# A change to a kernel

A Trainium2 kernel in raw Bass. Each change is traced through the code before it is run; then its result is given, and at the end why.

## The inputs

The reference program's inputs, by name, type and shape:

~~~text
x: float32 [50000, 256]
src: int32 [12500]
dst: int32 [12500]
edge_attr_64: float32 [12500, 64]
edge_weight: float32 [12500]
node_type_100: int32 [50000]
L0_gnn_W_qkv: float32 [768, 256]
L0_gnn_b_qkv: float32 [768]
L0_gnn_W_ff: float32 [256, 256]
L0_gnn_b_ff: float32 [256]
L1_gnn_embed_table: float32 [100, 256]
L1_gnn_W_dist: float32 [64, 256]
L1_gnn_b_dist: float32 [256]
L1_gnn_W_comb: float32 [512, 256]
L1_gnn_b_comb: float32 [256]
~~~

## The kernel

This version passes the check below. Parts that the changes do not touch are left out, as marked.

~~~python
from contextlib import ExitStack
import concourse.bass as bass
from concourse import mybir
import numpy as np
P = 128
ALU = mybir.AluOpType
ACT = mybir.ActivationFunctionType
AX = mybir.AxisListType
F32 = mybir.dt.float32
BF16 = mybir.dt.bfloat16
I32 = mybir.dt.int32
F32R = mybir.dt.float32r
EPS = 1e-5
FAR = 1.0e30
SKIP = float(1 << 20)
CUTOFF = 5.0
def after(eng, sem, count):
    if count > 0:
        eng.wait_ge(sem, count)
def build(nc, x, src, dst, attr, weight, ntype, w_qkv, b_qkv, w_ff, b_ff, table, w_dist, b_dist, w_comb, b_comb, out):
    N, D = x.shape
    E, RBF = attr.shape
    SPECIES = table.shape[0]
    DC = D // P
    HD = 32
    HPC = P // HD
    SCALE = float(1.0 / np.sqrt(HD))
    ROWS = 4
    STEP = P * ROWS
    SLOTS = 4
    G = -(-N // STEP)
    REST = N - (G - 1) * STEP
    REST_J = 3
    REST_P = REST // REST_J
    assert REST_P * REST_J == REST and REST_P % 16 == 0 and REST_P <= P and G % 2 == 0
    EB = 2 * P
    B = -(-E // EB)
    T = 2 * B
    FULL_T, REST_E = divmod(E, P)
    TL = 7
    NCH = T // TL
    CH = TL * P
    H8 = D // HD
    RC = NCH * H8
    assert NCH * TL == T and RC <= P
    CHUNKS = 10
    CHUNK = E // CHUNKS
    assert CHUNK * CHUNKS == E
    assert T == FULL_T + 1 and B % 2 == 1 and T <= P
    LEAD = 9
    AFTER = LEAD + B
    ctx = ExitStack()
    def sb(name, shape, dt=F32):
        return ctx.enter_context(nc.sbuf_tensor(name, shape, dt))
    def sem(name):
        return ctx.enter_context(nc.semaphore(name))
    def sems(name):
        return [sem(f"{name}{i}") for i in range(2)]
    ps = ctx.enter_context(nc.psum_tensor("ps", [P, 8, 512], F32))
    def bank(k):
        return ps[:, k, :].rearrange("p (c n) -> p c n", c=2)
    ident = sb("ident", [P, P])
# ... lines 63 to 71 left out
    w_mix = sb("w_mix", [P, DC, D])
    bc = sb("bc", [P, D])
    bc_mean = sb("bc_mean", [P, 1])
    bff_row = sb("bff_row", [P, D])
    bff_col = sb("bff_col", [P, DC])
    bqkv = sb("bqkv", [P, 3 * DC])
    raw = ExitStack()
    w_raw = raw.enter_context(nc.sbuf_tensor("w_raw", [P, 3 * DC + DC, D], F32))
    raw.close()
    z_lo = sb("z_lo", [P, 2, DC, ROWS * P], F32R)
    wff = sb("wff", [P, DC, D])
    wd = sb("wd", [RBF + 1, D])
    tab = sb("tab", [SPECIES, D])
    tab2 = sb("tab2", [SPECIES, 2, D], F32R)
    rows_i = sb("rows_i", [T, 3, P], I32)
    rows_f = sb("rows_f", [T, 4, P])
    cols = sb("cols", [P, 4, T])
    ct = sb("ct", [P, 4, T])
    ct_i = sb("ct_i", [P, T], I32)
    idx = sb("idx", [P, B, 6], I32)
# ... lines 92 to 105 left out
    zT = whole.enter_context(nc.sbuf_tensor("zT", [P, 2, DC, ROWS * P], F32))
    whole.close()
    z_hi = sb("z_hi", [P, 2, DC, ROWS * P], F32R)
    mix_hi, mix_lo = (sb(n, [P, DC, D], F32R) for n in ("mix_hi", "mix_lo"))
# ... lines 110 to 131 left out
    def so(name, shape, dt=F32):
        return sorting.enter_context(nc.sbuf_tensor(name, shape, dt))
# ... lines 134 to 146 left out
    def sx(name, shape, dt=F32):
        return softmax.enter_context(nc.sbuf_tensor(name, shape, dt))
# ... lines 149 to 152 left out
    def lp(name, shape, dt=F32):
        return last_pass.enter_context(nc.sbuf_tensor(name, shape, dt))
# ... lines 155 to 158 left out
    ev, num, zeT = (lp(n, [P, 2, 2, EB]) for n in ("ev", "num", "zeT"))
    agg = lp("agg", [P, 3, 2, EB])
    est = lp("est", [P, 2, 6])
    emv = lp("emv", [P, 2, 2])
    esd1, er1, ess, esd2, er2 = (lp(n, [P, 2]) for n in ("esd1", "er1", "ess", "esd2", "er2"))
    t2 = lp("t2", [P, 2, D])
    ye, oe = (lp(n, [P, 2, 2, D]) for n in ("ye", "oe"))
    ejunk = lp("ejunk", [P, 2, D])
    last_pass.close()
    xs, xd = (sb(n, [P, 2, 2, D]) for n in ("xs", "xd"))
    xs_hi, xs_lo, xd_hi, xd_lo = (sb(n, [P, 2, EB], F32R) for n in ("xs_hi", "xs_lo", "xd_hi", "xd_lo"))
    xdT, vT = (sb(n, [P, 2, 2, EB]) for n in ("xdT", "vT"))
    qr, kr = (sb(n, [P, 2, EB]) for n in ("qr", "kr"))
    prod = sb("prod", [P, 2 * D])
    rest = sb("rest", [P, 13 * D])
    s_w = sem("weights_landed")
    s_rows = sem("edge_rows_landed")
    s_pad = sem("pads_set")
    s_const = sem("constants_set")
    s_lane = sem("lane_ready")
    s_id = sem("ident_ready")
# ... lines 180 to 183 left out
    s_wtc = sem("weight_copied")
# ... lines 185 to 239 left out
    s_wlo = sem("weight_low_parts")
# ... lines 241 to 267 left out
    STEPS = ("flag0", "flag1", "flags", "running_maximum", "chunk_maximum", "flag_rows", "link0", "link1", "link2", "links", "far_links",
# ... lines 269 to 282 left out
    e_ev = sem("weighted_values_ready")
    e_num = sem("attention_sums_ready")
# ... lines 285 to 287 left out
    e_hot = sem("onehot_ready")
    e_embp = sem("embedding_product")
    e_emb = sem("embedding_copied")
    e_wdp = sem("filter_product")
    e_msg = sem("messages_ready")
    e_agg = sem("aggregate_ready")
    e_ffp = sem("ff_product")
    e_z = sem("edge_z_ready")
    e_zp = sem("edge_z_transposed")
    e_st = sem("edge_stats")
    e_mv = sem("edge_moments")
    e_s1 = sem("edge_std1")
    e_r1 = sem("edge_rstd1")
    e_mixp = sem("mix_product")
    e_aggp = sem("aggregate_product")
    e_t2 = sem("aggregate_term_copied")
    e_y = sem("edge_y_ready")
    e_ss = sem("edge_squares_summed")
    e_s2 = sem("edge_std2")
    e_r2 = sem("edge_rstd2")
    e_oe = sem("edge_output_ready")
    src_o = nc.dram_tensor("src_o", [E], I32).ap()
    dst_o = nc.dram_tensor("dst_o", [E], I32).ap()
    weight_o = nc.dram_tensor("weight_o", [E], F32).ap()
    attr_o = nc.dram_tensor("attr_o", [E, RBF], F32).ap()
    type_rows = nc.dram_tensor("type_rows", [T * P], F32).ap()
    xd_o = nc.dram_tensor("xd_o", [B, P, 2 * EB], F32).ap()
    v_o = nc.dram_tensor("v_o", [B, P, 2 * EB], F32).ap()
    a_o = nc.dram_tensor("a_o", [H8, T * P], F32).ap()
    same_o = nc.dram_tensor("same_o", [T * P], F32).ap()
# ... lines 318 to 324 left out
    def inside(g):
        return 0 <= g < G
    def size(g):
        return (REST_P, REST_J) if g == G - 1 else (P, ROWS)
    def half(g, j):
        return 2 + (2 * g + j // 2) % 3
    def split(g):
        return 2 if g == G - 1 else 3
    def within(b):
        return 0 <= b < B
    def in_parts(g):
        return within(g - LEAD)
    def lows(g):
        return DC * min(max(g - LEAD, 0), B)
    def flat(a):
        return a.rearrange("p c n -> p (c n)")
    def own(eng, passed):
        eng.sem_inc(passed, 1)
    A, AB, C = 5, slice(5, 7), 7
    @block.sync
    def _(sp):
        with nc.allow_non_contiguous_dma(reason="bias columns, once"):
# ... lines 347 to 360 left out
            for to, a in ((src_o, src), (dst_o, dst), (weight_o, weight)):
                sp.dma_start(to.rearrange("(a n) -> a n", n=CHUNK // 2), a.rearrange("(a n) -> a n", n=CHUNK // 2)).then_inc(o_copied, 16)
        def load(g):
            q = g % SLOTS
            sp.wait_ge(n_z, g - SLOTS + 1)
            sp.wait_ge(n_tp, 2 * (g - SLOTS + 1))
            if size(g) == (P, ROWS):
                sp.dma_start(xin[:, q, :], x_steps[g]).then_inc(n_x[q], 16)
            else:
                sp.dma_start(xin[0:REST_P, q, 0:REST_J * D], x_rest).then_inc(n_x[q], 16)
        def store(g):
            q = g % SLOTS
            sp.wait_ge(n_od, g + 1)
            sp.wait_ge(n_oa, g + 1)
            if size(g) == (P, ROWS):
                sp.dma_start(o_steps[g], on[:, q, :]).then_inc(n_out[q], 16)
            else:
                sp.dma_start(o_rest, on[0:REST_P, q, 0:REST_J * D]).then_inc(n_out[q], 16)
        def edge_rows(k, a):
            n = a.shape[0]
            full = n // P
            to = rows_f if k == 3 else rows_i
            sp.dma_start(to[0:full, k, :], a[0:full * P].rearrange("(t p) -> t p", p=P)).then_inc(s_rows, 16)
            sp.dma_start(to[full:full + 1, k, 0:n - full * P], a[full * P:n].rearrange("(t p) -> t p", t=1)).then_inc(s_rows, 16)
        def edge_weights():
            sp.dma_start(w_raw[:, 0:3 * DC, :], w_qkv.rearrange("(c p) n -> p c n", p=P)).then_inc(s_w, 16)
            sp.dma_start(w_raw[:, 3 * DC:, :], w_ff.rearrange("(c p) n -> p c n", p=P)).then_inc(s_w, 16)
            with nc.allow_non_contiguous_dma(reason="bias columns, once"):
                sp.dma_start(bqkv[:], b_qkv.rearrange("(c p) -> p c", p=P)).then_inc(s_w, 16)
            sp.dma_start(wd[0:RBF, :], w_dist).then_inc(s_w, 16)
            sp.dma_start(wd[RBF:RBF + 1, :], b_dist.rearrange("(a n) -> a n", a=1)).then_inc(s_w, 16)
            sp.dma_start(tab[:], table).then_inc(s_w, 16)
            sp.dma_start(b_raw[:, 0:2], b_qkv[0:2 * D].rearrange("(a k d) -> a k d", a=1, k=2).to_broadcast([P, 2, D])).then_inc(s_w, 16)
        def attributes():
            with sp.If(sp.value_load(unsorted[0:1, 0:1], min_val=0, max_val=E) < 2):
                sp.dma_start(attr_o, attr).then_inc(o_attr, 16)
        def row(a, lo, hi):
            return a[lo:hi].rearrange("(a n) -> a n", a=1)
        def chunk_load(t):
            if t == 0:
                sp.wait_ge(c_pad, 2)
                sp.dma_start(dch[0:H8, 1:CH + 2], row(dst_o, 0, CH + 1).to_broadcast([H8, CH + 1])).then_inc(c_dst, 16)
            elif t < NCH - 1:
                sp.dma_start(dch[H8 * t:H8 * (t + 1), :], row(dst_o, CH * t - 1, CH * (t + 1) + 1).to_broadcast([H8, CH + 2])).then_inc(c_dst, 16)
            else:
                n = E - (NCH - 1) * CH + 1
                sp.dma_start(dch[RC - H8:RC, 0:n], row(dst_o, E - n, E).to_broadcast([H8, n])).then_inc(c_dst, 16)
        def keep_values(b):
            par = b % 2
            sp.wait_ge(e_v, 2 * (b + 1))
            sp.dma_start(v_o[b], flat(vT[:, par])).then_inc(e_vo[par], 16)
        def keep_receivers(b):
            par = b % 2
            sp.wait_ge(e_xdc, b + 1)
            sp.dma_start(xd_o[b], flat(xdT[:, par])).then_inc(e_xdo[par], 16)
        def same_store(t):
            sp.wait_ge(c_mask, 1)
            sp.dma_start(row(same_o, CH * t, CH * (t + 1)), same_c[H8 * t:H8 * t + 1, :]).then_inc(c_same, 16)
        type_blocks = type_rows.rearrange("(b n) -> b n", n=EB)
        def type_load(n):
            par = n % 2
            after(sp, e_hot, n - 1)
            sp.dma_start(tybc[:, par, :], type_blocks[n:n + 1, :].to_broadcast([P, EB])).then_inc(e_tb[par], 16)
        def attribute_load(n):
            par = n % 2
            after(sp, e_atc, 3 * (n - 1))
            if n == B - 1:
                sp.dma_start(at[:, par, 0, :], attr_o[EB * n:EB * n + P, :]).then_inc(e_at[par], 16)
                sp.dma_start(at[0:REST_E, par, 1, :], attr_o[EB * n + P:E, :]).then_inc(e_at[par], 16)
            else:
                sp.dma_start(at[:, par, :, :], attr_blocks[n]).then_inc(e_at[par], 16)
        def value_load(n):
            par = n % 2
            after(sp, e_ev, n - 1)
            sp.dma_start(flat(v2[:, par]), v_o[n]).then_inc(l_ev[par], 16)
        def attention_load(n):
            par = n % 2
            after(sp, e_ev, n - 1)
            for q in range(HPC):
                sp.dma_start(abc[q * HD:(q + 1) * HD, par],
                             a_o[q:H8:HPC, EB * n:EB * (n + 1)].rearrange("(a c) n -> a c n", a=1).to_broadcast([HD, DC, EB])).then_inc(l_ev[par], 16)
        def same_load(n):
            par = n % 2
            after(sp, e_agg, 2 * (n - 1))
            sp.dma_start(sbc[:, par, :], row(same_o, EB * n, EB * (n + 1)).to_broadcast([P, EB])).then_inc(l_s[par], 16)
        def receiver_load(n):
            par = n % 2
            after(sp, e_z, 2 * (n - 1))
            sp.dma_start(flat(xd2[:, par]), xd_o[n]).then_inc(l_x[par], 16)
# ... lines 450 to 514 left out
    def _(pool):
# ... lines 516 to 528 left out
        def move(t, e0):
            own(pool, s_pool_passed)
            for to, a in ((m_rank, rank_i), (m_src, s_src), (m_dst, s_dst), (m_wgt, s_wgt)):
                pool.tensor_copy(to[:], a[:, t:t + 1] if isinstance(t, int) else a[:, bass.ds(t, 1)]).then_inc(q_col, 1)
            pool.dma_start(m_attr[:], attr[e0:e0 + P, :] if isinstance(t, int) else attr[bass.ds(e0, P), :]).then_inc(q_attr, 16)
            pool.wait_ge(q_col, 4 * (t + 1))
# ... lines 535 to 537 left out
            for to, a in ((src_o.rearrange("(n a) -> n a", a=1), m_src), (dst_o.rearrange("(n a) -> n a", a=1), m_dst),
                          (weight_o.rearrange("(n a) -> n a", a=1), m_wgt), (attr_o, m_attr)):
                pool.indirect_dma_start(to, bass.IndirectOffsetOnAxis(m_rank[:], 0), a[:], None,
                                        bounds_check=E - 1, oob_is_err=False).then_inc(q_out, 16)
            pool.wait_ge(q_out, 64 * (t + 1))
        pool.wait_ge(o_flag, 1)
        with pool.If(pool.value_load(unsorted[0:1, 0:1], min_val=0, max_val=E) > 1):
# ... lines 545 to 547 left out
            with nc.allow_non_contiguous_dma(reason="only where the receivers aren't in order"):
                for to, a in ((s_dst, dst), (s_src, src), (s_wgt, weight)):
                    pool.dma_start(to[:, 0:T - 1], a[0:(T - 1) * P].rearrange("(t p) -> p t", p=P)).then_inc(q_cols, 16)
                    pool.dma_start(to[:, T - 1:T], a[E - P:E].rearrange("(p a) -> p a", a=1)).then_inc(q_cols, 16)
            pool.wait_ge(q_base, 4)
            pool.dma_start(dst_chunk[:], dst[0:CHUNK].rearrange("(a n) -> a n", a=1).to_broadcast([P, CHUNK])).then_inc(q_chunk, 16)
# ... lines 554 to 564 left out
        def z_add(g):
            q = g % SLOTS
            np_, nj = size(g)
            pool.wait_ge(n_x[q], 16 * (g // SLOTS + 1))
            after(pool, n_st, g - 1)
            z = zin[0:np_, g % 2, 0:nj * D].rearrange("p (j d) -> p j d", j=nj)
            xx = xin[0:np_, q, 0:nj * D].rearrange("p (j d) -> p j d", j=nj)
            bb = bff_row[0:np_, :].rearrange("p (a d) -> p a d", a=1).to_broadcast([np_, nj, D])
            pool.tensor_tensor(z, xx, bb, ALU.add).then_inc(n_z, 1)
        def type_gather(t):
            pool.indirect_dma_start(ty[:, t, :], None, ntype_rows, bass.IndirectOffsetOnAxis(src_i[:, t:t + 1], 0)).then_inc(n_ty, 16)
        def gathers(n):
            par = n % 2
            after(pool, e_xdp, n - 1)
            for t in range(2):
                pool.indirect_dma_start(xd[:, par, t, :], None, x, bass.IndirectOffsetOnAxis(idx[:, n, 2 + t:3 + t], 0)).then_inc(e_g[par], 16)
            after(pool, e_xsp, n - 1)
            for t in range(2):
                pool.indirect_dma_start(xs[:, par, t, :], None, x, bass.IndirectOffsetOnAxis(idx[:, n, t:t + 1], 0)).then_inc(e_g[par], 16)
        def weigh(n):
            par = n % 2
            pool.wait_ge(l_ev[par], 80 * (n // 2 + 1))
            after(pool, e_num, 2 * (n - 1))
            after(pool, e_z, 2 * (n - 1))
            pool.tensor_tensor(ev[:, par], abc[:, par], v2[:, par], ALU.mult).then_inc(e_ev, 1)
        def scatter(n):
            par = n % 2
            pool.wait_ge(e_oe, 2 * (n + 1))
            for t in range(2):
                pool.indirect_dma_start(out, bass.IndirectOffsetOnAxis(idx[:, n, 4 + t:5 + t], 0), oe[:, par, t, :], None,
                                        bounds_check=N - 1, oob_is_err=False).then_inc(e_sc[par], 16)
        pool.iota(lane_i[:], [[0, 1]], base=0, channel_multiplier=1).then_inc(s_lane, 1)
        pool.wait_ge(s_w1, 16 * 4)
        for g in range(3):
            z_add(g)
# ... lines 600 to 635 left out
        pool.wait_ge(c_same, 16 * NCH)
        for i in range(-1, B + 4):
            if i == 4:
                for q in range(SLOTS):
                    pool.wait_ge(n_out[q], 16 * len(range(q, G, SLOTS)))
            if within(i - 4):
                scatter(i - 4)
            if within(i + 1):
                weigh(i + 1)
        for par in range(2):
            pool.wait_ge(e_sc[par], 32 * len(range(par, B, 2)))
    @block.tensor
    def _(pe):
        mm = pe.matmul
        pe.wait_ge(s_id, 1)
        pe.wait_ge(s_wchain, 7)
        for k in range(DC):
            last = mm(ps[:, 3, 0:D], ones_mean[:], wc[:, k, :], start=k == 0, stop=k == DC - 1)
        last.then_inc(s_cm, 1)
        def x_transposes(g):
            q = g % SLOTS
            np_, nj = size(g)
            pe.wait_ge(n_x[q], 16 * (g // SLOTS + 1))
            for c in range(DC):
                after(pe, n_tc, 2 * (g - 1) + c + 1)
                if in_parts(g - 1):
                    pe.wait_ge(n_zl, lows(g - 1) + c + 1)
                for j in range(nj):
                    last = pe.transpose(ps[:, c, j * P:j * P + np_], xin[0:np_, q, j * D + c * P:j * D + (c + 1) * P], ident[0:np_, 0:np_])
                last.then_inc(n_tp, 1)
# ... lines 666 to 685 left out
            last.then_inc(n_y, 1)
        def edge_columns():
            pe.wait_ge(s_ef, 1)
            for k in range(4):
                last = pe.transpose(ps[:, C, k * T:(k + 1) * T], rows_f[:, k, :], ident[0:T, 0:T])
            last.then_inc(s_ep, 1)
        def weight_transposes(k):
            pe.wait_ge(s_w, 16 * 7)
            after(pe, s_wtc, 3 * k)
            after(pe, s_wlo, 2 * k)
            for r in range(4 * DC):
                pe.transpose(ps[:, A + r // 4, (r % 4) * P:(r % 4 + 1) * P], w_raw[:, r, k * P:(k + 1) * P], ident[:]).then_inc(s_wtp, 1)
        def columns(n):
            par = n % 2
            pe.wait_ge(e_g[par], 64 * (n // 2 + 1))
            after(pe, e_prod, n)
            for c in range(DC):
                for t in range(2):
                    last = pe.transpose(bank(A)[:, c, t * P:(t + 1) * P], xd[:, par, t, c * P:(c + 1) * P], ident[:])
            last.then_inc(e_xdp, 1)
            after(pe, e_v, 2 * n)
            for c in range(DC):
                for t in range(2):
                    last = pe.transpose(bank(A + 1)[:, c, t * P:(t + 1) * P], xs[:, par, t, c * P:(c + 1) * P], ident[:])
            last.then_inc(e_xsp, 1)
        def edge_product(to, hi, lo, o):
            for t in range(2):
                e = t * P
                mm(to[:, t, :], ones_r[:], b_rows[:, o // D, :], start=True, stop=False)
                for k in range(DC):
                    mm(to[:, t, :], hi[:, k, e:e + P], w_hi[:, k, o:o + D], start=False, stop=False)
                    mm(to[:, t, :], hi[:, k, e:e + P], w_lo[:, k, o:o + D], start=False, stop=False)
                    last = mm(to[:, t, :], lo[:, k, e:e + P], w_hi[:, k, o:o + D], start=False, stop=k == DC - 1)
            return last
        def q_product(b):
            pe.wait_ge(e_xdh, b + 1)
            pe.wait_ge(e_xdl, b + 1)
            after(pe, e_q, b)
            edge_product(bank(C), xd_hi, xd_lo, 0).then_inc(e_qp, 1)
        def k_product(b):
            pe.wait_ge(e_xsh, b + 1)
            pe.wait_ge(e_xsl, b + 1)
            pe.wait_ge(e_xdc, b + 1)
            edge_product(bank(A), xs_hi, xs_lo, D).then_inc(e_kp, 1)
        def v_product(b):
            to = bank(A + 1)
            for c in range(2):
                o = 2 * D + c * P
                for k in range(DC):
                    mm(to[:, c, :], w_hi[:, k, o:o + P], xs_hi[:, k, :], start=k == 0, stop=False)
                    mm(to[:, c, :], w_hi[:, k, o:o + P], xs_lo[:, k, :], start=False, stop=False)
                    last = mm(to[:, c, :], w_lo[:, k, o:o + P], xs_hi[:, k, :], start=False, stop=k == DC - 1)
            last.then_inc(e_vp, 1)
        def score_chunks():
            pe.wait_ge(e_att, B)
            pe.wait_ge(e_prod, B)
            pe.wait_ge(e_v, 2 * B)
            for g in range(TL):
                last = pe.transpose(ps[0:RC, A + g // 4, (g % 4) * P:(g % 4 + 1) * P], att[:, g * RC:(g + 1) * RC], ident[:])
            last.then_inc(c_att, 1)
        def chunk_ends(n):
            pe.wait_ge(c_step, step[("flags", "flag_rows", "chunk_sum")[n]])
            if n == 0:
                pe.wait_ge(e_q, B)
            else:
                pe.wait_ge(c_step, step[("", "chunk_maximum", "maximum_columns")[n]])
            of = [flags[:, k:k + 1] for k in range(3)] if n == 0 else [seg_c[:, CH - 1:CH], seg_c[:, 0:1]]
            for k, col in enumerate(of):
                last = mm(ps[0:1, C, k * P:k * P + RC], col, ident[0:RC, 0:RC], start=True, stop=True)
            last.then_inc(c_edge, 1)
        def carry_columns(n):
            pe.wait_ge(c_step, step["sum_carries" if n else "maximum_carries"])
            for k in range(2):
                last = mm(ps[0:RC, C, 3 * P + k:3 * P + k + 1], cr[0:1, k, :], one_col[0:1, :], start=True, stop=True)
            last.then_inc(c_colp, 1)
        def type_transposes():
            pe.wait_ge(n_tf, 1)
            pe.wait_ge(c_step, step["difference"])
            pe.transpose(ps[0:T, A, 0:P], tyf[:], ident[:]).then_inc(s_tyt, 1)
        FF, ZP, MIX, AGG, AT, EMB, WD = (0, 1), 2, 3, 4, 5, 6, 7
        def ff(n):
            par = n % 2
            pe.wait_ge(e_num, 2 * (n + 1))
            after(pe, e_z, 2 * (n - 1))
            for c in range(2):
                for k in range(DC):
                    last = mm(bank(FF[par])[:, c, :], wff[:, k, c * P:(c + 1) * P], num[:, par, k, :], start=k == 0, stop=k == DC - 1)
            last.then_inc(e_ffp, 1)
        def z_rows(n):
            par = n % 2
            pe.wait_ge(e_z, 2 * (n + 1))
            after(pe, e_st, n)
            for t in range(2):
                for c in range(DC):
                    last = pe.transpose(bank(ZP)[:, t, c * P:(c + 1) * P], zeT[:, par, c, t * P:(t + 1) * P], ident[:])
            last.then_inc(e_zp, 1)
        def rows_product(to, cols_of, weights, bias):
            for t in range(2):
                if bias:
                    mm(to[:, t, :], ones_r[:], b_rows[:, 2, :], start=True, stop=False)
                for k in range(DC):
                    last = mm(to[:, t, :], cols_of[:, k, t * P:(t + 1) * P], weights[:, k, :], start=k == 0 and not bias, stop=k == DC - 1)
            return last
        def mix(n):
            after(pe, e_y, 2 * n)
            rows_product(bank(MIX), zeT[:, n % 2], w_mix, False).then_inc(e_mixp, 1)
        def aggregate(n):
            pe.wait_ge(e_agg, 2 * (n + 1))
            after(pe, e_t2, n)
            rows_product(bank(AGG), agg[:, n % 3], wc[:, DC:2 * DC, :], True).then_inc(e_aggp, 1)
        def attribute_columns(n):
            pe.wait_ge(e_atc, 3 * (n + 1))
            after(pe, e_atT, n)
            for t in range(2):
                last = pe.transpose(ps[0:RBF + 1, AT, t * P:(t + 1) * P], atc[:, t, :], ident[:])
            last.then_inc(e_atp, 1)
        def embedding(n):
            pe.wait_ge(e_hot, n + 1)
            after(pe, e_emb, n)
            for c in range(2):
                for k in range(2):
                    last = mm(bank(EMB)[:, c, :], tab2[:, k, c * P:(c + 1) * P], hot[0:SPECIES, :], start=k == 0, stop=k == 1)
            last.then_inc(e_embp, 1)
        def filters(n):
            pe.wait_ge(e_atT, n + 1)
            after(pe, e_msg, n)
            for c in range(2):
                last = mm(bank(WD)[:, c, :], wd[:, c * P:(c + 1) * P], atT[:], start=True, stop=True)
            last.then_inc(e_wdp, 1)
# ... lines 815 to 817 left out
        pe.wait_ge(s_hs, 5)
        mm(ps[0:1, 4, 0:1], descents[:], one_col[0:T, :], start=True, stop=True).then_inc(o_sum, 1)
        pe.wait_ge(s_wready, 2)
        pe.wait_ge(o_flag, 1)
        for g in range(G):
# ... lines 823 to 830 left out
                carry_columns(0)
            if g == AFTER + 16:
                chunk_ends(2)
            if g == AFTER + 18:
                carry_columns(1)
            if g == AFTER + 33:
                type_transposes()
            if b == 0:
                pe.wait_ge(s_wtc, 6)
                pe.wait_ge(s_wlo, 4)
                pe.wait_ge(s_brow, 2)
            if within(b):
                columns(b)
            z_product(g, 0)
            if inside(g + 1):
                x_transposes(g + 1)
            if g == 5:
                edge_columns()
            if g == 6 or g == 7:
# ... lines 850 to 878 left out
    def _(act):
        def zT_copy(g):
            for c in range(DC):
                act.wait_ge(n_tp, 2 * g + c + 1)
                after(act, n_y, 2 * (g - 1))
                to = z_hi if in_parts(g) else zT
                act.activation(to[:, g % 2, c, :], ps[:, c, :], ACT.Identity, bias=bff_col[:, c:c + 1]).then_inc(n_tc, 1)
        def std1(g):
            q = g % SLOTS
            np_, nj = size(g)
            act.wait_ge(n_mv, g + 1)
            after(act, n_r1, g - SLOTS + 1)
            act.activation(sd1[0:np_, q, 0:nj], mv[0:np_, q, 0:nj, 1], ACT.Sqrt, bias=eps_col[0:np_, :]).then_inc(n_s1, 1)
# ... lines 892 to 904 left out
        def final(g):
            q = g % SLOTS
            np_, nj = size(g)
            act.wait_ge(n_r2, g + 1)
            after(act, n_out[q], 16 * (g // SLOTS))
            for j in range(split(g)):
                last = act.activation(on[0:np_, q, j * D:(j + 1) * D], yn[0:np_, q, j * D:(j + 1) * D], ACT.Copy,
                                      scale=r2[0:np_, q, j:j + 1])
            last.then_inc(n_oa, 1)
        def weight_copies(k):
            act.wait_ge(s_wtp, 8 * k + 4)
            act.activation(w_hi[:, k, 0:2 * D], ps[:, A, :], ACT.Copy).then_inc(s_wtc, 1)
            act.wait_ge(s_wtp, 8 * k + 8)
            act.activation(w_hi[:, k, 2 * D:3 * D], ps[:, A + 1, 0:D], ACT.Copy).then_inc(s_wtc, 1)
            act.activation(wff[:, k, :], ps[:, A + 1, D:2 * D], ACT.Copy).then_inc(s_wtc, 1)
        def parts(n):
            par = n % 2
            act.wait_ge(e_xdp, n + 1)
            after(act, e_qp, n)
            act.activation(flat(xd_hi), ps[:, A, :], ACT.Copy).then_inc(e_xdh, 1)
            after(act, e_xdo[par], 16 * (n // 2))
            act.activation(flat(xdT[:, par]), ps[:, A, :], ACT.Copy).then_inc(e_xdc, 1)
            act.wait_ge(e_xsp, n + 1)
            after(act, e_vp, n)
            act.activation(flat(xs_hi), ps[:, A + 1, :], ACT.Copy).then_inc(e_xsh, 1)
        def q_copy(b):
            act.wait_ge(e_qp, b + 1)
            after(act, e_prod, b)
            act.activation(flat(qr), ps[:, C, :], ACT.Copy).then_inc(e_q, 1)
        def v_copy(b):
            par = b % 2
            act.wait_ge(e_vp, b + 1)
            after(act, e_vo[par], 16 * (b // 2))
            for c in range(2):
                act.activation(vT[:, par, c, :], bank(A + 1)[:, c, :], ACT.Identity, bias=bqkv[:, 4 + c:5 + c]).then_inc(e_v, 1)
        def scaled(n):
            par = n % 2
            act.wait_ge(e_at[par], 16 * (n // 2 + (2 if n == B - 1 else 1)))
            after(act, e_atp, n)
            for t in range(2):
                act.activation(atc[:, t, 0:RBF], at[:, par, t, :], ACT.Copy, scale=cut[:, n, t:t + 1]).then_inc(e_atc, 1)
            act.activation(atc[:, :, RBF], cut[:, n, 0:2], ACT.Copy).then_inc(e_atc, 1)
        def attribute_copy(n):
            act.wait_ge(e_atp, n + 1)
            after(act, e_wdp, n)
            act.activation(atT[:], ps[0:RBF + 1, 5, 0:EB], ACT.Copy).then_inc(e_atT, 1)
        def embedding_copy(n):
            act.wait_ge(e_embp, n + 1)
            after(act, e_msg, n)
            act.activation(flat(emb), ps[:, 6, :], ACT.Copy).then_inc(e_emb, 1)
        def edge_std1(n):
            act.wait_ge(e_mv, 2 * (n + 1))
            after(act, e_r1, n)
            act.activation(esd1[:], emv[:, :, 1], ACT.Sqrt, bias=eps_col[:]).then_inc(e_s1, 1)
        def agg_term(n):
            act.wait_ge(e_aggp, n + 1)
            after(act, e_y, 2 * n)
            act.activation(flat(t2), ps[:, 4, :], ACT.Copy).then_inc(e_t2, 1)
        def edge_squares(n):
            par = n % 2
            act.wait_ge(e_y, 2 * (n + 1))
            after(act, e_s2, n)
            for t in range(2):
                last = act.activation(ejunk[:, t, :], ye[:, par, t, :], ACT.Square, scale=float(D ** -0.5), accum_out=ess[:, t:t + 1])
            last.then_inc(e_ss, 1)
            act.wait_ge(e_ss, n + 1)
            after(act, e_r2, n)
            act.activation(esd2[:], ess[:], ACT.Sqrt, bias=eps_col[:]).then_inc(e_s2, 1)
        def edge_final(n):
            par = n % 2
            act.wait_ge(e_r2, n + 1)
            after(act, e_sc[par], 32 * (n // 2))
            for t in range(2):
                act.activation(oe[:, par, t, :], ye[:, par, t, :], ACT.Copy, scale=er2[:, t:t + 1]).then_inc(e_oe, 1)
        act.wait_ge(s_w1, 16 * 4)
        zT_copy(0)
        std1(0)
        for g in range(G):
# ... lines 983 to 998 left out
            if g == 3:
                act.wait_ge(s_wready, 2)
                for k in range(DC):
                    act.activation(mix_hi[:, k, :], w_mix[:, k, :], ACT.Copy).then_inc(s_mix, 1)
            if within(b):
                q_copy(b)
# ... lines 1005 to 1008 left out
            if g == AFTER + 33:
                act.wait_ge(s_tyt, 1)
                act.activation(ty_rows[:], ps[0:T, A, 0:P], ACT.Copy).then_inc(s_tyc, 1)
        squares(G - 1)
        final(G - 2)
        final(G - 1)
        act.wait_ge(c_out, 16)
        act.wait_ge(c_same, 16 * NCH)
        scaled(0)
        for i in range(-1, B + 3):
            if within(i + 1):
                attribute_copy(i + 1)
            if within(i + 2):
                scaled(i + 2)
            if within(i - 3):
                edge_final(i - 3)
            if within(i - 2):
                edge_std1(i - 2)
                agg_term(i - 2)
            if within(i + 1):
                embedding_copy(i + 1)
            if within(i - 2):
                edge_squares(i - 2)
    @block.vector
    def _(dve):
        dve.memset(half_pi[:], float(np.pi) / 2).then_inc(s_hs, 1)
# ... lines 1035 to 1050 left out
        for c in range(2 * DC):
            dve.tensor_scalar(wc[:, c, :], wc[:, c, :], wc_mean[:, c:c + 1], None, ALU.subtract).then_inc(s_wchain, 1)
        dve.tensor_scalar(bc[:], bc[:], bc_mean[:], None, ALU.subtract).then_inc(s_wchain, 1)
        dve.wait_ge(s_wchain, 7)
        dve.wait_ge(o_rows, 16 * 4)
# ... lines 1056 to 1059 left out
        for c in range(DC):
            dve.tensor_tensor(w_mix[:, c, :], wc[:, c, :], ps[:, 3, 0:D], ALU.subtract).then_inc(s_wready, 1)
        dve.wait_ge(o_sum, 1)
        dve.tensor_copy(unsorted[:], ps[0:1, 4, 0:1]).then_inc(o_flag, 1)
# ... lines 1064 to 1101 left out
        def pairs(a):
            return a.rearrange("p (b t) -> p b t", t=2)
        def edge_floats():
            dve.wait_ge(s_rows, 16 * 8)
            dve.tensor_copy(rows_f[:, 0:3, :], rows_i[:]).then_inc(s_ef, 1)
# ... lines 1107 to 1136 left out
        def stats(g):
            np_, nj = size(g)
            dve.wait_ge(n_z, g + 1)
            after(dve, n_mv, g - SLOTS + 1)
            for j in range(nj):
                last = dve.bn_stats(stat[0:np_, g % SLOTS, j, :], zin[0:np_, g % 2, j * D:(j + 1) * D])
            last.then_inc(n_st, 1)
        def moments(g):
            q = g % SLOTS
            np_, nj = size(g)
            dve.wait_ge(n_st, g + 1)
            after(dve, n_s1, g - SLOTS + 1)
            for j in range(nj):
                last = dve.bn_aggr(mv[0:np_, q, j, :], stat[0:np_, q, j, :])
            last.then_inc(n_mv, 1)
        def rstd1(g):
            q = g % SLOTS
            np_, nj = size(g)
            dve.wait_ge(n_s1, g + 1)
            after(dve, n_yy, 2 * (g - SLOTS + 1))
            dve.reciprocal(r1[0:np_, q, 0:nj], sd1[0:np_, q, 0:nj]).then_inc(n_r1, 1)
        def y(g, h):
            q = g % SLOTS
            np_, nj = size(g)
            dve.wait_ge(n_r1, g + 1)
            after(dve, n_ss, g - SLOTS + 1)
            after(dve, n_od, g - SLOTS + 1)
            after(dve, n_oa, g - SLOTS + 1)
            dve.wait_ge(n_y, 2 * g + h + 1)
            for j in range(2 * h, min(2 * h + 2, nj)):
                last = dve.scalar_tensor_tensor(out=yn[0:np_, q, j * D:(j + 1) * D], in0=ps[0:np_, half(g, j), (j % 2) * D:(j % 2 + 1) * D],
                                                scalar=r1[0:np_, q, j:j + 1], in1=bc[0:np_, :], op0=ALU.mult, op1=ALU.add)
            last.then_inc(n_yy, 1)
        def rstd2(g):
            q = g % SLOTS
            np_, nj = size(g)
            dve.wait_ge(n_s2, g + 1)
            after(dve, n_od, g - SLOTS + 1)
            after(dve, n_oa, g - SLOTS + 1)
            dve.reciprocal(r2[0:np_, q, 0:nj], sd2[0:np_, q, 0:nj]).then_inc(n_r2, 1)
        def final(g):
            q = g % SLOTS
            np_, nj = size(g)
            dve.wait_ge(n_r2, g + 1)
            after(dve, n_out[q], 16 * (g // SLOTS))
            for j in range(split(g), nj):
                last = dve.tensor_scalar(on[0:np_, q, j * D:(j + 1) * D], yn[0:np_, q, j * D:(j + 1) * D],
                                         r2[0:np_, q, j:j + 1], None, ALU.mult)
            last.then_inc(n_od, 1)
        def receiver_low(n):
            dve.wait_ge(e_xdc, n + 1)
            dve.wait_ge(e_xdh, n + 1)
            after(dve, e_qp, n)
            dve.tensor_tensor(xd_lo[:], xdT[:, n % 2], xd_hi[:], ALU.subtract).then_inc(e_xdl, 1)
        def source_low(n):
            dve.wait_ge(e_xsh, n + 1)
            after(dve, e_vp, n)
            dve.tensor_tensor(xs_lo[:], bank(A + 1), xs_hi[:], ALU.subtract).then_inc(e_xsl, 1)
        def z_low(g):
            for c in range(DC):
                dve.wait_ge(n_tc, 2 * g + c + 1)
                after(dve, n_y, 2 * (g - 1))
                dve.scalar_tensor_tensor(out=z_lo[:, g % 2, c, :], in0=ps[:, c, :], scalar=bff_col[:, c:c + 1], in1=z_hi[:, g % 2, c, :],
                                         op0=ALU.add, op1=ALU.subtract).then_inc(n_zl, 1)
        by_chunk = att[:].rearrange("p (g r h) -> p r g h", g=TL, h=H8)
        def scores(b):
            dve.wait_ge(e_kp, b + 1)
            dve.wait_ge(e_q, b + 1)
            dve.tensor_tensor(prod[:], ps[:, A, :], flat(qr), ALU.mult).then_inc(e_prod, 1)
            dve.wait_ge(e_prod, b + 1)
            heads = prod[:].rearrange("p (t h f) -> p t h f", t=2, f=HD)
            r, g = divmod(2 * b, TL)
            if g + 1 < TL:
                dve.tensor_reduce(by_chunk[:, r, g:g + 2, :], heads, AX.X, ALU.add).then_inc(e_att, 1)
            else:
                dve.tensor_reduce(by_chunk[:, r, g, :], heads[:, 0], AX.X, ALU.add)
                dve.tensor_reduce(by_chunk[:, r + 1, 0, :], heads[:, 1], AX.X, ALU.add).then_inc(e_att, 1)
        def weight_low(k):
            dve.wait_ge(s_wtc, 3 * (k + 1))
            dve.tensor_tensor(w_lo[:, k, 0:2 * D], ps[:, A, :], w_hi[:, k, 0:2 * D], ALU.subtract).then_inc(s_wlo, 1)
            dve.tensor_tensor(w_lo[:, k, 2 * D:3 * D], ps[:, A + 1, 0:D], w_hi[:, k, 2 * D:3 * D], ALU.subtract).then_inc(s_wlo, 1)
        def bias_parts():
            dve.wait_ge(s_w, 16 * 7)
            dve.tensor_copy(b_raw[:, 2, :], bc[:]).then_inc(s_blow, 1)
            dve.wait_ge(s_blow, 1)
            dve.tensor_copy(b_rows[0:1], b_raw[0:1]).then_inc(s_brow, 1)
            dve.tensor_copy(b_hi[HD:HD + 1], b_raw[HD:HD + 1]).then_inc(s_blow, 1)
            dve.wait_ge(s_blow, 2)
            dve.tensor_tensor(b_rows[HD:HD + 1], b_raw[HD:HD + 1], b_hi[HD:HD + 1], ALU.subtract).then_inc(s_brow, 1)
        def table_parts():
            dve.wait_ge(s_w, 16 * 7)
            dve.tensor_copy(tab2[:, 0, :], tab[:]).then_inc(s_tab, 1)
            dve.wait_ge(s_tab, 1)
            dve.tensor_tensor(tab2[:, 1, :], tab[:], tab2[:, 0, :], ALU.subtract).then_inc(s_tab, 1)
        scores_c = ps[0:RC, AB, :].rearrange("p a n -> p (a n)")[:, 0:CH]
        def in_rows(n, k):
            dve.wait_ge(c_edge, n + 1)
            src = ps[0:1, C, 0:k * P].rearrange("p (k n) -> p k n", n=P)[:, :, 0:RC].rearrange("p k (t h) -> p k h t", h=H8)
            for j in range(k):
                last = dve.tensor_copy(row4[0:1, j, :].rearrange("p (h t) -> p h t", h=H8), src[:, j])
            last.then_inc(c_step, 1)
            dve.wait_ge(c_step, step[("flag_rows", "maximum_rows", "sum_rows")[n]])
        def carries(n, link, first, op):
            dve.tensor_tensor_scan(out=lr[0:1, 0, 1:RC + 1], data0=link[0:1, 2, :], data1=row4[0:1, 0, :], initial=first, op0=op[0], op1=op[1]).then_inc(c_step, 1)
            dve.tensor_tensor_scan(out=lr[0:1, 1, 1:RC + 1][:, ::-1], data0=link[0:1, 3, ::-1], data1=row4[0:1, 1, ::-1], initial=first, op0=op[0], op1=op[1]).then_inc(c_step, 1)
            dve.wait_ge(c_step, step["sum_scans" if n else "maximum_scans"])
            for k in range(2):
                dve.tensor_tensor(cr[0:1, k, :].rearrange("p (t h) -> p h t", h=H8), lr[0:1, k, 2 * k:2 * k + RC].rearrange("p (h t) -> p h t", h=H8),
                                  link[0:1, k, :].rearrange("p (h t) -> p h t", h=H8), op[0]).then_inc(c_step, 1)
        def carry_in(n):
            dve.wait_ge(c_colp, n + 1)
            dve.tensor_copy(carry[:, n, :], ps[0:RC, C, 3 * P:3 * P + 2]).then_inc(c_step, 1)
            dve.wait_ge(c_step, step["sum_columns" if n else "maximum_columns"])
        def softmax_step(k):
# ... lines 1251 to 1295 left out
            elif k == 12:
                dve.wait_ge(c_step, step["maximum"])
                dve.tensor_tensor(run_c[:], scores_c, a_c[:], ALU.subtract).then_inc(c_step, 1)
            elif k == 14:
                dve.wait_ge(c_ex, 1)
# ... lines 1301 to 1318 left out
                    last.then_inc(c_step, 1)
            elif k == 25:
                dve.wait_ge(c_step, step["reciprocal"])
                dve.tensor_tensor(a_c[:], ex_c[:], run_c[:], ALU.mult).then_inc(c_step, 1)
        def sums(n):
            par = n % 2
            dve.wait_ge(l_s[par], 16 * (n // 2 + 1))
            dve.wait_ge(e_ev, n + 1)
            after(dve, e_num, 2 * n)
            after(dve, e_ffp, n - 1)
            for c in range(2):
                dve.tensor_tensor_scan(out=num[:, par, c, :], data0=sbc[:, par, :], data1=ev[:, par, c, :],
                                       initial=num[:, 1 - par, c, EB - 1:EB] if n else 0.0, op0=ALU.mult, op1=ALU.add).then_inc(e_num, 1)
        def edge_z(n):
            par = n % 2
            dve.wait_ge(e_ffp, n + 1)
            dve.wait_ge(l_x[par], 16 * (n // 2 + 1))
            after(dve, e_zp, n - 1)
            after(dve, e_mixp, n - 1)
            for c in range(2):
                dve.scalar_tensor_tensor(out=zeT[:, par, c, :], in0=bank(par)[:, c, :], scalar=bff_col[:, c:c + 1], in1=xd2[:, par, c, :],
                                         op0=ALU.add, op1=ALU.add).then_inc(e_z, 1)
        def messages(n):
            par = n % 2
            now, past = n % 3, (n - 1) % 3
            dve.wait_ge(e_wdp, n + 1)
            dve.wait_ge(e_emb, n + 1)
            after(dve, e_agg, 2 * n)
            dve.tensor_tensor(msg[:], bank(7), emb[:], ALU.mult).then_inc(e_msg, 1)
            dve.wait_ge(e_msg, n + 1)
            after(dve, e_aggp, n - 2)
            for c in range(2):
                dve.tensor_tensor_scan(out=agg[:, now, c, :], data0=sbc[:, par, :], data1=msg[:, c, :],
                                       initial=agg[:, past, c, EB - 1:EB] if n else 0.0, op0=ALU.mult, op1=ALU.add).then_inc(e_agg, 1)
        def onehot(n):
            par = n % 2
            dve.wait_ge(e_tb[par], 16 * (n // 2 + 1))
            after(dve, e_embp, n)
            dve.tensor_scalar(hot[0:SPECIES, :], tybc[0:SPECIES, par, :], lane[0:SPECIES, 0:1], None, ALU.is_equal).then_inc(e_hot, 1)
        def edge_stats(n):
            dve.wait_ge(e_zp, n + 1)
            after(dve, e_mv, 2 * n)
            for t in range(2):
                last = dve.bn_stats(est[:, t, :], bank(2)[:, t, :])
            last.then_inc(e_st, 1)
            dve.wait_ge(e_st, n + 1)
            after(dve, e_s1, n)
            for t in range(2):
                dve.bn_aggr(emv[:, t, :], est[:, t, :]).then_inc(e_mv, 1)
        def edge_y(n):
            par = n % 2
            dve.wait_ge(e_s1, n + 1)
            after(dve, e_y, 2 * n)
            dve.reciprocal(er1[:], esd1[:]).then_inc(e_r1, 1)
            dve.wait_ge(e_r1, n + 1)
            dve.wait_ge(e_mixp, n + 1)
            dve.wait_ge(e_t2, n + 1)
            after(dve, e_oe, 2 * (n - 1))
            for t in range(2):
                dve.scalar_tensor_tensor(out=ye[:, par, t, :], in0=bank(3)[:, t, :], scalar=er1[:, t:t + 1], in1=t2[:, t, :],
                                         op0=ALU.mult, op1=ALU.add).then_inc(e_y, 1)
        def edge_rstd2(n):
            dve.wait_ge(e_s2, n + 1)
            after(dve, e_oe, 2 * n)
            dve.reciprocal(er2[:], esd2[:]).then_inc(e_r2, 1)
# ... lines 1384 to 1387 left out
        for g in range(G):
# ... lines 1389 to 1420 left out
            if g == 4:
                dve.wait_ge(s_mix, 2)
                for k in range(DC):
                    dve.tensor_tensor(mix_lo[:, k, :], w_mix[:, k, :], mix_hi[:, k, :], ALU.subtract).then_inc(s_mix, 1)
            if g == LEAD + 30:
                table_parts()
# ... lines 1427 to 1446 left out
_INS = ["x", "src", "dst", "edge_attr_64", "edge_weight", "node_type_100", "L0_gnn_W_qkv", "L0_gnn_b_qkv", "L0_gnn_W_ff",
        "L0_gnn_b_ff", "L1_gnn_embed_table", "L1_gnn_W_dist", "L1_gnn_b_dist", "L1_gnn_W_comb", "L1_gnn_b_comb"]
def kernel(**inputs):
# ... lines 1450 to 1455 left out
    for name in _INS:
        a = _np.ascontiguousarray(inputs[name])
        arrays[f"in_{name}_dram"] = a
        args.append(nc.dram_tensor(f"in_{name}_dram", a.shape, _mybir.dt.from_np(a.dtype), kind="ExternalInput").ap())
    out = nc.dram_tensor("out_dram", inputs["x"].shape, _mybir.dt.float32, kind="ExternalOutput").ap()
# ... lines 1461 to 1464 left out
~~~

## The check

Each version is built for the chip and then run in the instruction-level simulator with its race detector on. The run must end, and the outputs must be finite and agree with the reference within bounds. A version can fail by a data race, a semaphore race, a deadlock, NaN or inf, wrong values, a read of memory that it has not written, or a refusal by the build. The simulator fills memory that was never written with NaN and refuses most reads of bytes that still belong to an earlier tile.

## Change 1, to the kernel above

~~~diff
--- before.py
+++ after.py
@@ -79,7 +79,7 @@
     w_raw = raw.enter_context(nc.sbuf_tensor("w_raw", [P, 3 * DC + DC, D], F32))
     raw.close()
     z_lo = sb("z_lo", [P, 2, DC, ROWS * P], F32R)
-    wff = sb("wff", [P, DC, D])
+    wff_hi, wff_lo = (sb(n, [P, DC, D], F32R) for n in ("wff_hi", "wff_lo"))
     wd = sb("wd", [RBF + 1, D])
     tab = sb("tab", [SPECIES, D])
     tab2 = sb("tab2", [SPECIES, 2, D], F32R)
@@ -167,6 +167,8 @@
     last_pass.close()
     xs, xd = (sb(n, [P, 2, 2, D]) for n in ("xs", "xd"))
     xs_hi, xs_lo, xd_hi, xd_lo = (sb(n, [P, 2, EB], F32R) for n in ("xs_hi", "xs_lo", "xd_hi", "xd_lo"))
+    ze_hi, ze_lo = (z_lo[:, 0, c, :].rearrange("p (c n) -> p c n", c=2) for c in range(DC))
+    num_hi, num_lo = (z_lo[:, 1, c, :].rearrange("p (c n) -> p c n", c=2) for c in range(DC))
     xdT, vT = (sb(n, [P, 2, 2, EB]) for n in ("xdT", "vT"))
     qr, kr = (sb(n, [P, 2, EB]) for n in ("qr", "kr"))
     prod = sb("prod", [P, 2 * D])
@@ -294,6 +296,10 @@
     e_ffp = sem("ff_product")
     e_z = sem("edge_z_ready")
     e_zp = sem("edge_z_transposed")
+    e_nh = sem("attention_sum_high_parts")
+    e_nl = sem("attention_sum_low_parts")
+    e_zh = sem("edge_z_high_parts")
+    e_zl = sem("edge_z_low_parts")
     e_st = sem("edge_stats")
     e_mv = sem("edge_moments")
     e_s1 = sem("edge_std1")
@@ -587,6 +593,16 @@
             after(pool, e_num, 2 * (n - 1))
             after(pool, e_z, 2 * (n - 1))
             pool.tensor_tensor(ev[:, par], abc[:, par], v2[:, par], ALU.mult).then_inc(e_ev, 1)
+        def edge_z_low(n):
+            pool.wait_ge(e_z, 2 * (n + 1))
+            pool.wait_ge(e_zh, n + 1)
+            after(pool, e_mixp, n)
+            pool.tensor_tensor(flat(ze_lo), flat(zeT[:, n % 2]), flat(ze_hi), ALU.subtract).then_inc(e_zl, 1)
+        def sum_low(n):
+            pool.wait_ge(e_num, 2 * (n + 1))
+            pool.wait_ge(e_nh, n + 1)
+            after(pool, e_ffp, n)
+            pool.tensor_tensor(flat(num_lo), flat(num[:, n % 2]), flat(num_hi), ALU.subtract).then_inc(e_nl, 1)
         def scatter(n):
             par = n % 2
             pool.wait_ge(e_oe, 2 * (n + 1))
@@ -642,6 +658,10 @@
                 scatter(i - 4)
             if within(i + 1):
                 weigh(i + 1)
+            if within(i):
+                sum_low(i)
+            if within(i - 1):
+                edge_z_low(i - 1)
         for par in range(2):
             pool.wait_ge(e_sc[par], 32 * len(range(par, B, 2)))
     @block.tensor
@@ -692,7 +712,7 @@
         def weight_transposes(k):
             pe.wait_ge(s_w, 16 * 7)
             after(pe, s_wtc, 3 * k)
-            after(pe, s_wlo, 2 * k)
+            after(pe, s_wlo, 3 * k)
             for r in range(4 * DC):
                 pe.transpose(ps[:, A + r // 4, (r % 4) * P:(r % 4 + 1) * P], w_raw[:, r, k * P:(k + 1) * P], ident[:]).then_inc(s_wtp, 1)
         def columns(n):
@@ -765,11 +785,16 @@
         FF, ZP, MIX, AGG, AT, EMB, WD = (0, 1), 2, 3, 4, 5, 6, 7
         def ff(n):
             par = n % 2
-            pe.wait_ge(e_num, 2 * (n + 1))
+            pe.wait_ge(e_nh, n + 1)
+            pe.wait_ge(e_nl, n + 1)
             after(pe, e_z, 2 * (n - 1))
             for c in range(2):
+                to = bank(FF[par])[:, c, :]
                 for k in range(DC):
-                    last = mm(bank(FF[par])[:, c, :], wff[:, k, c * P:(c + 1) * P], num[:, par, k, :], start=k == 0, stop=k == DC - 1)
+                    hi, lo = (w[:, k, c * P:(c + 1) * P] for w in (wff_hi, wff_lo))
+                    mm(to, hi, num_hi[:, k, :], start=k == 0, stop=False)
+                    mm(to, hi, num_lo[:, k, :], start=False, stop=False)
+                    last = mm(to, lo, num_hi[:, k, :], start=False, stop=k == DC - 1)
             last.then_inc(e_ffp, 1)
         def z_rows(n):
             par = n % 2
@@ -788,7 +813,15 @@
             return last
         def mix(n):
             after(pe, e_y, 2 * n)
-            rows_product(bank(MIX), zeT[:, n % 2], w_mix, False).then_inc(e_mixp, 1)
+            pe.wait_ge(e_zh, n + 1)
+            pe.wait_ge(e_zl, n + 1)
+            for t in range(2):
+                for k in range(DC):
+                    hi, lo = (a[:, k, t * P:(t + 1) * P] for a in (ze_hi, ze_lo))
+                    mm(bank(MIX)[:, t, :], hi, mix_hi[:, k, :], start=k == 0, stop=False)
+                    mm(bank(MIX)[:, t, :], hi, mix_lo[:, k, :], start=False, stop=False)
+                    last = mm(bank(MIX)[:, t, :], lo, mix_hi[:, k, :], start=False, stop=k == DC - 1)
+            last.then_inc(e_mixp, 1)
         def aggregate(n):
             pe.wait_ge(e_agg, 2 * (n + 1))
             after(pe, e_t2, n)
@@ -837,7 +870,7 @@
                 type_transposes()
             if b == 0:
                 pe.wait_ge(s_wtc, 6)
-                pe.wait_ge(s_wlo, 4)
+                pe.wait_ge(s_wlo, 6)
                 pe.wait_ge(s_brow, 2)
             if within(b):
                 columns(b)
@@ -916,7 +949,7 @@
             act.activation(w_hi[:, k, 0:2 * D], ps[:, A, :], ACT.Copy).then_inc(s_wtc, 1)
             act.wait_ge(s_wtp, 8 * k + 8)
             act.activation(w_hi[:, k, 2 * D:3 * D], ps[:, A + 1, 0:D], ACT.Copy).then_inc(s_wtc, 1)
-            act.activation(wff[:, k, :], ps[:, A + 1, D:2 * D], ACT.Copy).then_inc(s_wtc, 1)
+            act.activation(wff_hi[:, k, :], ps[:, A + 1, D:2 * D], ACT.Copy).then_inc(s_wtc, 1)
         def parts(n):
             par = n % 2
             act.wait_ge(e_xdp, n + 1)
@@ -956,6 +989,14 @@
             act.wait_ge(e_mv, 2 * (n + 1))
             after(act, e_r1, n)
             act.activation(esd1[:], emv[:, :, 1], ACT.Sqrt, bias=eps_col[:]).then_inc(e_s1, 1)
+        def edge_z_high(n):
+            act.wait_ge(e_z, 2 * (n + 1))
+            after(act, e_mixp, n)
+            act.activation(flat(ze_hi), flat(zeT[:, n % 2]), ACT.Copy).then_inc(e_zh, 1)
+        def sum_high(n):
+            act.wait_ge(e_num, 2 * (n + 1))
+            after(act, e_ffp, n)
+            act.activation(flat(num_hi), flat(num[:, n % 2]), ACT.Copy).then_inc(e_nh, 1)
         def agg_term(n):
             act.wait_ge(e_aggp, n + 1)
             after(act, e_y, 2 * n)
@@ -1022,6 +1063,10 @@
                 scaled(i + 2)
             if within(i - 3):
                 edge_final(i - 3)
+            if within(i):
+                sum_high(i)
+            if within(i - 1):
+                edge_z_high(i - 1)
             if within(i - 2):
                 edge_std1(i - 2)
                 agg_term(i - 2)
@@ -1215,6 +1260,7 @@
             dve.wait_ge(s_wtc, 3 * (k + 1))
             dve.tensor_tensor(w_lo[:, k, 0:2 * D], ps[:, A, :], w_hi[:, k, 0:2 * D], ALU.subtract).then_inc(s_wlo, 1)
             dve.tensor_tensor(w_lo[:, k, 2 * D:3 * D], ps[:, A + 1, 0:D], w_hi[:, k, 2 * D:3 * D], ALU.subtract).then_inc(s_wlo, 1)
+            dve.tensor_tensor(wff_lo[:, k, :], ps[:, A + 1, D:2 * D], wff_hi[:, k, :], ALU.subtract).then_inc(s_wlo, 1)
         def bias_parts():
             dve.wait_ge(s_w, 16 * 7)
             dve.tensor_copy(b_raw[:, 2, :], bc[:]).then_inc(s_blow, 1)
@@ -1325,7 +1371,8 @@
             dve.wait_ge(l_s[par], 16 * (n // 2 + 1))
             dve.wait_ge(e_ev, n + 1)
             after(dve, e_num, 2 * n)
-            after(dve, e_ffp, n - 1)
+            after(dve, e_nh, n - 1)
+            after(dve, e_nl, n - 1)
             for c in range(2):
                 dve.tensor_tensor_scan(out=num[:, par, c, :], data0=sbc[:, par, :], data1=ev[:, par, c, :],
                                        initial=num[:, 1 - par, c, EB - 1:EB] if n else 0.0, op0=ALU.mult, op1=ALU.add).then_inc(e_num, 1)
@@ -1334,7 +1381,8 @@
             dve.wait_ge(e_ffp, n + 1)
             dve.wait_ge(l_x[par], 16 * (n // 2 + 1))
             after(dve, e_zp, n - 1)
-            after(dve, e_mixp, n - 1)
+            after(dve, e_zh, n - 1)
+            after(dve, e_zl, n - 1)
             for c in range(2):
                 dve.scalar_tensor_tensor(out=zeT[:, par, c, :], in0=bank(par)[:, c, :], scalar=bff_col[:, c:c + 1], in1=xd2[:, par, c, :],
                                          op0=ALU.add, op1=ALU.add).then_inc(e_z, 1)
~~~

### Trace

1. Diff in order.
   - `wff` (F32) becomes `wff_hi, wff_lo`, each `[P, DC, D]` F32R.
   - `ze_hi, ze_lo` become views of `z_lo[:, 0, c, :]`, and `num_hi, num_lo` views of `z_lo[:, 1, c, :]`.
   - Four semaphores are added: `e_nh`, `e_nl`, `e_zh`, `e_zl`.
   - Pool gains `edge_z_low` and `sum_low`, called at i-1 and i.
   - PE: the `s_wlo` waits become 3k and 6; `ff` and `mix` use three F32R products each.
   - Act: `wff_hi` copy, `edge_z_high`, `sum_high`, called at i-1 and i.
   - DVE: `weight_low` gains a third subtract. `sums` swaps its `e_ffp` wait for `e_nh`/`e_nl`, and `edge_z` swaps `e_mixp` for `e_zh`/`e_zl`.

2. Shapes. `bank` splits 512 into c=2 × n=256 and `prod` holds 2·D, as many words as the one 512-word bank it is computed from, so D=256 and DC=2. `z_lo` is `[P,2,2,512]`. `z_lo[:, 0, 0, :]` is 512 wide and becomes `[P,2,256]`, the shape of `zeT[:, par]`. The four views take words 0-511, 512-1023, 1024-1535 and 1536-2047 of the row, so they are disjoint. `flat` gives 512 on every operand of the new copies and subtracts.

3. Space. `wff` took 2·256·4 = 2048 B; the pair takes 4096 B, a growth of 2048 B per partition. `z_lo` (8192 B) still follows `raw.close()` and fits over `w_raw` (8·256·4 = 8192 B). The total cannot be formed with allocations left out, nor can the semaphore count. Growth is small; this stays a residual risk only.

4. Weight path. For k=0, Act makes `s_wtc` 1, 2, 3, the third after `wff_hi`. DVE waits for 3, then reads `ps[:, A+1, D:2*D]`, so Act and DVE never share bank 6 at that point. DVE makes `s_wlo` 1, 2, 3. PE for k=1 waits `s_wtc` 3 and `s_wlo` 3 before overwriting banks 5 and 6. For k=1 the counts reach 6 and 6, and `b == 0` waits for both before `columns(0)`. Could a stale 2k or 4 remain? The two printed waits are both changed. `wff_hi` and `wff_lo` are complete before PE reaches `ff`, since PE itself waited for 6 and 6.

5. Is `z_lo` still needed when `sum_high(0)` writes `num_hi`? DVE writes it in `z_low(g)` and `z_product` (partly left out) reads it, for g from 9 to 9+B-1. Each `z_product` ends in `n_y`, and DVE's `y(g, h)` waits `n_y >= 2g+h+1`. DVE reaches `sums(0)` after the main loop, judging by `same_o` and `a_o`, which come out of that loop's softmax and feed `l_s` and `l_ev`. Act waits `e_num >= 2`, which therefore carries the order from PE's reads and DVE's writes. The later writer of `ze_hi` waits `e_z >= 2` and inherits it too.

6. `num` cycle.
   - n=0: `sums` gives `e_num` 2; Act copies to `num_hi`, `e_nh` 1; Pool waits both, subtracts, `e_nl` 1; PE waits both, `e_ffp` 1.
   - n=1: Act waits `e_ffp >= 1`, and that `ff(0)` had waited `e_nl` 1, so Pool's read of `num_hi` is also over. Pool's write of `num_lo` waits `e_ffp` 1.
   - n=2: `sums` overwrites `num[0]` after `e_nh >= 1` and `e_nl >= 1`, the only two remaining readers from trip 0. The carry read by `sums(1)` from `num[0]` is closed by `after(dve, e_num, 2 * n)` = 4.
   - n=B-1: thresholds B for `e_nh`/`e_nl`, both produced since `within(i)` includes B-1.
   The removed `e_ffp` wait protected PE's read of `num`, which is gone.

7. `zeT` cycle. Readers are now `z_rows`, `edge_z_high` and `edge_z_low`. `edge_z(2)` waits `e_zp` 1, `e_zh` 1, `e_zl` 1, covering all three for trip 0. `edge_z_high(1)` waits `e_mixp >= 1`; `mix(0)` had waited `e_zl` 1, so Pool's read of `ze_hi` is done. The FF bank is still held by `after(pe, e_z, 2 * (n - 1))`: `ff(2)` waits 2. Dropping `e_mixp` from `edge_z` exposes no PSUM access, because `edge_y` waits `e_mixp` itself before reading bank 3.

8. Operands. Pool's subtracts touch SBUF only, so the Trainium skill's PSUM page ban on GPSIMD does not apply. In every new product both operands are F32R, and the fp32 output fills half a 2 KiB bank. Groups: `start` is true only on the first product with k=0, and `stop` only on the last. Column half 0 finishes before half 1 starts, so the clear of the bank's written-bits by the second group hits no open sum, as the PSUM page describes. `mix_hi` and `mix_lo` are written at g=3 and g=4 by Act and DVE, long before. The Trainium skill does not say whether Pool may write F32R; elementwise dtype conversion on output is the ordinary reading.

9. Values. hi·hi + hi·lo + lo·hi approximates the fp32 product; only lo·lo is dropped, the same scheme as `edge_product`. In `mix`, hi and lo of z are the stationary side, `[P,128]`, with 256-column weights, which gives rows of edges as before.

10. Can the new waits form a cycle? Pool at i=5: `scatter(1)`, `weigh(6)`, `sum_low(5)`, `edge_z_low(4)`. `weigh(6)` waits `e_z >= 10`, meaning `edge_z(4)`, which needs `ff(4)`, which needs `sum_low(4)` from Pool's trip 4. `sum_low(5)` needs `sums(5)`, which needs `weigh(5)`, also trip 4. `scatter(1)` needs `edge_final(1)`, Act trip 4.
    Act at i=5: `edge_final(2)` needs `edge_rstd2(2)`, which needs `edge_squares(2)`, Act trip 4. Then come `sum_high(5)` and `edge_z_high(4)`. The latter needs `mix(3)`, which needs `e_y` 6, so `edge_y(2)`, fed by `edge_std1(2)` and `agg_term(2)` of Act trip 4.
    At i=-1 only `weigh(0)` runs; at i=0, `weigh(1)` has no effective `e_z` wait, then `sum_low(0)`. Last trips: `edge_z_low(B-1)` and `edge_z_high(B-1)` run at i=B.

11. The call order in PE's and DVE's last-pass loops is left out. A cycle would need, for instance, DVE to place `edge_z(i)` before `edge_rstd2(i-3)`, since Act reaches `sum_high(i)` only after `edge_final(i-3)`. Act's stages (sums at i, z at i-1, statistics at i-2) and Pool's match an `edge_z(i-1)` placement, under which step 10 finds no cycle. This remains the chief uncertainty.

12. Weighing. No race, semaphore fault or illegal operand appears in the printed lines. The riskiest new access is Act's write of `num_hi` over `z_lo`. It is closed by `act.wait_ge(e_num, 2 * (n + 1))` behind DVE's `dve.wait_ge(n_y, 2 * g + h + 1)`, and on later trips by `after(act, e_ffp, n)`. The remaining risks are a cycle through the unseen loop orders, then space. The forecast is a pass.

Verdict before the run: it passes the check (chance of passing: 80 in 100).

### Result

The version passed the check. It also gave the right result on a Trainium2 chip.

## Why change 1 passed

A near version failed with a data race:

~~~text
RaceCondition: Single-core race (core 0)
WRITE(xs_hi) without proper synchronization with prior op WRITE(ev) which is Pool instruction #415, but this WRITE is only synchronized with Pool instructions through #414.
Prior Instruction I-3080 :  PL TensorTensor wait:S[values_and_attention_landed1]>=80 out=[dt.float32@ev_set+512:[[1024, 128], [1, 512]]] in=[dt.float32@abc_set+512:[[1024, 128], [1, 512]], dt.float32@v2_set+512:[[1024, 128], [1, 512]]] op=AluOpType.mult  update:S[weighted_values_ready]++1
[cut]
~~~

From that version to this one:

~~~diff
--- before.py
+++ after.py
@@ -168,6 +168,6 @@
     xs, xd = (sb(n, [P, 2, 2, D]) for n in ("xs", "xd"))
     xs_hi, xs_lo, xd_hi, xd_lo = (sb(n, [P, 2, EB], F32R) for n in ("xs_hi", "xs_lo", "xd_hi", "xd_lo"))
-    ze_hi, ze_lo = xd_hi, xd_lo
-    num_hi, num_lo = xs_hi, xs_lo
+    ze_hi, ze_lo = (z_lo[:, 0, c, :].rearrange("p (c n) -> p c n", c=2) for c in range(DC))
+    num_hi, num_lo = (z_lo[:, 1, c, :].rearrange("p (c n) -> p c n", c=2) for c in range(DC))
     xdT, vT = (sb(n, [P, 2, 2, EB]) for n in ("xdT", "vT"))
     qr, kr = (sb(n, [P, 2, EB]) for n in ("qr", "kr"))
~~~

The place most likely to break is the memory behind the new high and low parts. The stack that holds `ev`, `num` and `zeT` ends at `last_pass.close()`, and `xs_hi`, `xs_lo`, `xd_hi`, `xd_lo` are allocated afterwards, so they can reuse those bytes.

The near version used `num_hi, num_lo = xs_hi, xs_lo`. Its message pairs WRITE(xs_hi) with WRITE(ev), Pool #415. The output `ev_set+512` and the wait for 80 on `values_and_attention_landed1` fit `weigh(1)`. The writer is not named; likely it is `sum_high(0)`. That waits `e_num` 2, and `sums(0)` waits only `e_ev` 1, hence likely Pool #414, `weigh(0)`. Nothing orders `weigh(1)` before it, although both touch the same bytes.

Here the four views are cut from `z_lo`, allocated before those scratch tensors and never closed in the printed lines. Its earlier tenant is `w_raw`, and its own use ends with the node loop. The count `n_y`, awaited in `y`, puts PE's reads of it before `y`. The later `e_num` wait in `sum_high` then orders the new writes, if the left-out loop puts `sums` last. Reuse between trips is held by `after(act, e_ffp, n)`, `after(act, e_mixp, n)` and their Pool twins.

The deciding rule, that tensors sharing bytes need an ordering between their accesses, comes from the code's allocation order and the message.

The trace in hindsight. The forecast was right. Steps 5 to 7 decided it: the old readers of `z_lo` are finished, and each part is rewritten only after the product that read it. 

One gap: no step compares the parts' home with the scratch closed at `last_pass.close()`, the hazard that the near run showed. Step 3 places `z_lo` over `w_raw` but does not ask about `ev`.

Step 5 guessed that `sums(0)` follows the main loop, and step 11 guessed DVE's call order; both rest on left-out lines. Step 8 left Pool's write of F32R to ordinary reading. The pass settles, for this build and run, space and semaphore count, that operand, and the doubt about a cycle.

To carry over. When new values are put into an existing buffer, check which tensors share its bytes through a closed allocation stack, and whether the new writer's waits cover every access to those tensors that is still live, including the next trip's.
